# A change to a kernel

A Trainium2 kernel in raw Bass. Each change is traced through the code before it is run; then its result is given, and at the end why.

## The inputs

From the reference program:

~~~python
kernel_name = 'mk_gnn_resnorm_d2_gnn_r16_fe69d6'
_drawn_inputs = setup_inputs
def setup_inputs(seed: int=0):
    np.random.seed(seed)
    _w = jnp.asarray
    def _rec_inputs():
        import jax
        import jax.numpy as jnp
        _gk = jax.random.key(seed)
        x = -0.0004402 + 1 * jax.random.normal(jax.random.fold_in(_gk, 1), (6250, 16), jnp.float32)
        src = jax.random.randint(jax.random.fold_in(_gk, 2), (200000,), 0, 6250, jnp.int32)
        dst = jax.random.randint(jax.random.fold_in(_gk, 3), (200000,), 0, 6250, jnp.int32)
        _o = jnp.argsort(dst, stable=True)
        src = src[_o]
        dst = dst[_o]
        edge_attr_16 = -3.57403e-05 + 0.999761 * jax.random.normal(jax.random.fold_in(_gk, 12), (200000, 16), jnp.float32)
        return (x, src, dst, edge_attr_16)
    x, src, dst, edge_attr_16 = _rec_inputs()
    def _L0_gnn_setup():
        import jax, jax.numpy as jnp
        import numpy as np
        N_NODES = 1875
        N_EDGES = 18750
        IN_FEATS = 16
        OUT_FEATS = 16
        EDGE_DIM = 16
        key = jax.random.key(seed)
        ks = jax.random.split(key, 8)
        feat = jax.random.normal(ks[0], (N_NODES, IN_FEATS), dtype=jnp.float32)
        efeat = jax.random.normal(ks[1], (N_EDGES, EDGE_DIM), dtype=jnp.float32)
        W_msg = jax.random.normal(ks[2], (EDGE_DIM, IN_FEATS * OUT_FEATS), dtype=jnp.float32) * 0.1
        b_msg = jnp.zeros((IN_FEATS * OUT_FEATS,), dtype=jnp.float32)
        W_attn = jax.random.normal(ks[3], (EDGE_DIM, IN_FEATS * OUT_FEATS), dtype=jnp.float32) * 0.1
        b_attn = jnp.zeros((IN_FEATS * OUT_FEATS,), dtype=jnp.float32)
        src = jax.random.randint(ks[4], (N_EDGES,), 0, N_NODES, dtype=jnp.int32)
        dst = jax.random.randint(ks[5], (N_EDGES,), 0, N_NODES, dtype=jnp.int32)
        return {'feat': feat, 'efeat': efeat, 'W_msg': W_msg, 'b_msg': b_msg, 'W_attn': W_attn, 'b_attn': b_attn, 'src': src, 'dst': dst}
    _L0_gnn_all = _L0_gnn_setup()
    _L0_gnn_in = {k: v for k, v in _L0_gnn_all.items() if k in ('W_msg', 'b_msg', 'W_attn', 'b_attn')}
    del _L0_gnn_all
    def _L1_gnn_setup():
        import jax, jax.numpy as jnp
        import numpy as np
        N_NODES = 6250
        N_EDGES = 200000
        D_FEAT = 16
        key = jax.random.key(seed)
        k1, k2, k3 = jax.random.split(key, 3)
        x = jax.random.normal(k1, (N_NODES, D_FEAT), dtype=jnp.float32)
        edge_index = jax.random.randint(k2, (2, N_EDGES), 0, N_NODES, dtype=jnp.int64)
        edge_attr = jax.random.normal(k3, (N_EDGES, D_FEAT), dtype=jnp.float32)
        return {'x': x, 'edge_index': edge_index, 'edge_attr': edge_attr}
    _L1_gnn_all = _L1_gnn_setup()
    _L1_gnn_in = {k: v for k, v in _L1_gnn_all.items() if k in ()}
    del _L1_gnn_all
    return {'x': x, 'src': src, 'dst': dst, 'edge_attr_16': edge_attr_16, 'L0_gnn_W_msg': _L0_gnn_in['W_msg'], 'L0_gnn_b_msg': _L0_gnn_in['b_msg'], 'L0_gnn_W_attn': _L0_gnn_in['W_attn'], 'L0_gnn_b_attn': _L0_gnn_in['b_attn']}
def setup_inputs(seed=0):
    import zlib
    import numpy as np
    out = dict(_drawn_inputs(seed))
    spreads = {'L0_gnn_b_msg': (0.0, 0.1), 'L0_gnn_b_attn': (0.0, 0.1)}
    factors = {}
    for name, (base, spread) in spreads.items():
        noise = np.random.default_rng([zlib.crc32(name.encode()), seed]).standard_normal(out[name].shape)
        drawn = base * np.exp(spread * noise) if base else spread * noise
        out[name] = jnp.asarray(drawn.astype(out[name].dtype))
    for name, factor in factors.items():
        out[name] = (out[name] * factor).astype(out[name].dtype)
    return out
~~~

## The kernel

This version passes the check below. Parts that the changes do not touch are left out, as marked.

~~~python
import concourse.bass as bass
from concourse import mybir
from contextlib import ExitStack
import math
N = 6250
E = 200000
L = 8
NC = 49
NP = 128 * NC
EB = 512
NB = 391
EC = 1563
# ... lines 13 to 25 left out
BIG = -1.0e35
NONE = 100000.0
PADS = -1.0e25
LOW = -3.0e38
WIDE = 880.0
NQE = 4
def plan(upto):
    done, t = [-5, -1], 0
    while len(done) < NQ:
        if upto(t + 1) >= min(CH * (len(done) + 1), EC):
            done.append(t)
        else:
            t += 1
    cover = [max(q for q in range(NQ) if done[q] + 5 <= t) for t in range(RC)]
    return upto, {t: q for q, t in enumerate(done)}, cover
FULL = plan(lambda t: min(EC, 64 + 8 * t))
RCAPS = [56, 45, 43, 41, 40, 40, 39, 38, 38, 37, 37, 36, 36, 35, 35, 35, 34, 34, 34, 33, 33, 33, 32, 32, 32, 32, 31, 31, 31,
         30, 30, 30, 30, 29, 29, 29, 28, 28, 28, 27, 27, 26, 26, 25, 25, 24, 23, 22]
RANKS = [1, 2, 3, 4, 5, 0] + list(range(6, NC - 1))
CAPS = [38] + [RCAPS[x] for x in RANKS]
CAND = 8
# ... lines 47 to 53 stand in the diff
NBT = NB + 5
FAKE = 32 * (NP - N)
HALF = [0] + [12 + math.ceil(5.5 * math.sqrt(32 * c)) for c in range(1, NC + 1)]
WLO = max(h - 32 * c for c, h in enumerate(HALF))
CUTC = [1, CAND + 1, 28, NC + 1]
RUNLO = [WLO + 32 * c - HALF[c] for c in CUTC[0:3]]
RUNHI = [WLO + 32 * (c - 1) + HALF[c - 1] for c in CUTC[1:4]]
PART = [sum(c >= x for x in CUTC[1:3]) for c in range(NC + 1)]
BY_ACT = [c for c in range(1, NC + 1) if c % 5 in (2, 4)]
BY_DVE = [c for c in range(1, NC + 1) if c not in BY_ACT]
def sizes(d):
    return min((s for s in ([8] * e + [6] * f for e in range(9) for f in range(4)) if sum(s) == d), key=len)
GRP, FIRST, LAST = [], [], []
for k in range(NC):
    FIRST.append(len(GRP))
    for a, n in enumerate(sizes(DEG[k])):
        GRP.append((k, sum(sizes(DEG[k])[:a]), n, a))
    LAST.append(len(GRP) - 1)
NGR = len(GRP)
PAIR, FROM = [], []
for g in range(NGR):
    FROM.append(len(PAIR))
    PAIR += [(g, 2 * x) for x in range(GRP[g][2] // 2)]
FROM.append(len(PAIR))
RING = 64
AT, OLD, at, held = [], [], 0, []
for g in range(NGR):
    n = GRP[g][2]
# ... lines 82 to 85 left out
    AT.append(at)
    OLD.append(max(over) if over else None)
    at += n
STEPS, MADE, USED, p, c = [], {}, {}, 0, 0
while c < NGR:
    i = len(STEPS)
    cons = c if MADE.get(LAST[GRP[c][0]], i) < i else None
    spare = cons is not None and p < NGR and i % 12 == 6 and c + 1 < NGR and p > LAST[GRP[c + 1][0]]
    prod = p if not spare and p < NGR and (OLD[p] is None or USED.get(OLD[p], i) <= i - 2) else None
    STEPS.append((prod, cons))
    if prod is not None:
        MADE[p] = i
        p += 1
    if cons is not None:
        USED[c] = i
        c += 1
CUTS = [(0, 16), (16, 32), (32, RK1)]
FR = 80
FAT, at = [], 0
for g in range(NGR):
    if at + GRP[g][2] > FR:
        at = 0
    FAT.append(at)
    at += GRP[g][2]
PLACE, PREV = {}, []
# ... lines 111 to 116 stand in the diff
ADDS = [c for p, c in STEPS[-8:] if p is None]
def KEPT(n):
    return (n + 1) // 2
def gnn_kernel(nc, xt, dst, src, ea, eat, es, wc, cst, cst2, out):
    f32, bf16, i32 = mybir.dt.float32, mybir.dt.bfloat16, mybir.dt.int32
    ALU, ACT, AX = mybir.AluOpType, mybir.ActivationFunctionType, mybir.AxisListType
    RECD = nc.dram_tensor("rec_d", [EP, RW], i32, kind="Internal").ap()
    RTD = nc.dram_tensor("rt_d", [NR, 4], f32, kind="Internal").ap()
    NIDD = nc.dram_tensor("nid_d", [NR + 2], f32, kind="Internal").ap()
    E0D = nc.dram_tensor("e0_d", [NR], f32, kind="Internal").ap()
    CND = nc.dram_tensor("cn_d", [NR], f32, kind="Internal").ap()
    MKD = nc.dram_tensor("mk_d", [RC, MW], f32, kind="Internal").ap()
    FLD = nc.dram_tensor("fl_d", [2, RC], f32, kind="Internal").ap()
    FLGD = nc.dram_tensor("flg_d", [RC, L * 128], bf16, kind="Internal").ap()
    YD = nc.dram_tensor("y_d", [NP, 32], f32, kind="Internal").ap()
    DTD = nc.dram_tensor("dt_d", [ZROW + 1, DW], f32, kind="Internal").ap()
    ctx = ExitStack()
    with ctx:
        def sb(name, shape, dt=f32):
            return ctx.enter_context(nc.sbuf_tensor(name, shape, dt))
        def sem(name):
            return ctx.enter_context(nc.semaphore(name))
        AR = sb("AR", [128, ARENA])
# ... lines 140 to 198 left out
        CS = sb("CS", [128, 884])
# ... lines 200 to 297 left out
        XE = reg([128, 17 * sum(xtop)], i32)
# ... lines 299 to 308 left out
        OUTR = reg([128, NC, 32])
# ... lines 310 to 316 left out
        spare = XP[:, max(DEG[MAIN - 1:]):roff[1], :].rearrange("p j k -> p (j k)").bitcast(f32)
# ... lines 318 to 320 left out
        STS = spare[:, 19 * NC:19 * NC + 3 * REST].rearrange("p (x c) -> p x c", c=REST)
        SSI = spare[:, 19 * NC:19 * NC + 3 * REST].bitcast(i32).rearrange("p (x c) -> p x c", c=REST)
        YS = CS[:, 128:128 + 16 * REST].rearrange("p (c w) -> p c w", w=16)
        SQS = YN[:, 0:REST, 0:16]
# ... lines 325 to 329 left out
        RCL = sb("RCL", [128, REST])
# ... lines 331 to 343 left out
        names = """d_cs d_f d_w d_w2 d_sr d_i0 d_ini d_sc0 d_rl d_s1 d_tl d_mkd d_out d_xn d_fl d_fg d_lr d_fx
            v_hm v_ev v_x1 v_x3 v_tot v_id v_hist v_perm v_tab v_low v_M v_sa v_ln v_p v_pc v_q v_blk v_q0 v_e0 v_c a_c d_b0 d_wr d_c2 v_srch v_rr v_tr v_rb v_w v_gi
# ... lines 346 to 348 left out
            g_m g_b d_sc d_x a_sq p_sq p_c p_v v_nrm a_x a_p a_out d_y d_yl d_yz v_xm d_xg v_ys d_ou v_ad""".split()
        S = {n: sem(n) for n in names}
# ... lines 351 to 361 left out
        d_h0 = [sem(f"d_h0_{a}") for a in range(LAST[0] + 1)]
        d_hl = [sem(f"d_hl{a}") for a in range(LAST[NC - 1] - FIRST[NC - 1] + 1)]
# ... lines 364 to 377 left out
        def hg_sem(g):
            k, j0, n, a = GRP[g]
            return d_h0[a] if k == 0 else d_hl[a] if k == NC - 1 else d_h[g % 4]
        def hg_count(g):
            k, j0, n, a = GRP[g]
            if k in (0, NC - 1):
                return 16 * min(n, CAPS[k] - j0)
            return 16 * sum(min(GRP[h][2], CAPS[GRP[h][0]] - GRP[h][1]) for h in range(FIRST[1], g + 1) if h % 4 == g % 4)
        def em(g, lo=0, hi=None):
            hi = GRP[g][2] if hi is None else hi
            return EMR[:, 512 * (AT[g] + lo):512 * (AT[g] + hi)]
        def feat(g, lo=0, hi=None):
            k, j0, n, a = GRP[g]
            hi = n if hi is None else hi
            return HGF[:, 16 * (FAT[g] + lo):16 * (FAT[g] + hi)]
# ... lines 393 to 399 left out
        def twice(x):
            return x.unsqueeze(2).broadcast_to([128, x.shape[1], 2, 16])
        block = ctx.enter_context(nc.Block())
        @block.sync
        def _(sp):
# ... lines 405 to 417 left out
            sp.dma_start(YD.rearrange("(p c) w -> p c w", c=NC), OUTR[:, :, :]).then_inc(S["d_yz"], 16)
# ... lines 419 to 423 left out
            for k, part in enumerate((0, 0, 0, 1, 1, 2)):
# ... lines 425 to 431 left out
            def regular():
                sp.wait_ge(S["d_y"], 16 * MAIN)
# ... lines 434 to 439 left out
                sp.dma_start(out[127 * NC:N, :].unsqueeze(0), XNN[127:128, 0:N - 127 * NC, :]).then_inc(S["d_out"], 16)
                sp.wait_ge(S["d_out"], 48)
                sp.wait_ge(S["d_ou"], 16 * REST)
            def general():
# ... lines 444 to 475 left out
                def mask(t):
# ... lines 477 to 479 left out
                    sp.dma_start(MK[:, t % 3, :], MKD[t:t + 1, :].broadcast_to([128, MW])).then_inc(d_mk[t % 3], 16)
# ... lines 481 to 491 left out
                def masks(t, nt, pace):
# ... lines 493 to 499 left out
                    if t == 4:
                        sp.wait_ge(S["v_tr"], 12)
                        for h in range(2):
                            for k in range(2):
                                sp.dma_start(FLD[k, 120 * h:120 * h + 120].unsqueeze(1), FLT[:, h, k:k + 1])\
                                  .then_inc(S["d_fl"], 16)
                    if t == 6:
                        sp.wait_ge(S["d_fl"], 64)
                        for h in range(2):
                            for k in range(2):
                                sp.dma_start(FLG2[:, k, h, :], FLD[k:k + 1, :].broadcast_to([128, RC])).then_inc(S["d_fg"], 16)
                    if t == 8:
                        sp.dma_start(tiles[:, NS:RC, :], DI[:, :].unsqueeze(1).broadcast_to([128, RC - NS, DW])).then_inc(S["d_ini"], 16)
# ... lines 513 to 530 left out
                sp.dma_start(out[127 * NC:N, :].unsqueeze(0), Y2[127:128, 0:N - 127 * NC, :]).then_inc(S["d_out"], 16)
# ... lines 532 to 534 left out
        def _(g):
# ... lines 536 to 547 left out
            g.memset(OUTR[:, :, :], 0.0).then_inc(S["g_m"], 1)
# ... lines 549 to 552 left out
            def run_of(x):
                g.indirect_dma_start(WRUN[x][:, :], None, dst.unsqueeze(1), bass.IndirectOffsetOnAxis(ap=RI[:, x:x + 1], axis=0))\
# ... lines 555 to 558 left out
            g.indirect_dma_start(SRC0[:, :], None, src.unsqueeze(1), bass.IndirectOffsetOnAxis(ap=R0[:, 0:1], axis=0)).then_inc(S["d_b0"], 16)
            run_of(2)
            g.wait_ge(S["g_m"], 6)
            def gather(k, h):
                j0, n = GRP[h][1:3]
                if h - 4 >= FIRST[1]:
                    g.wait_ge(hg_sem(h - 4), hg_count(h - 4))
                for j in range(j0, min(j0 + n, CAPS[k])):
                    user = PREV[FROM[h] + (j - j0) // 2]
                    if (j - j0) % 2 == 0 and user >= 0:
                        g.wait_ge(S["v_mult"], user + 1)
                    at = xoff[k % 3] + 17 * j
                    node = SRC0[:, j:j + 1] if k == 0 else XE[:, at:at + 1]
                    g.indirect_dma_start(feat(h, j - j0, j - j0 + 1), None, xt,
                                         bass.IndirectOffsetOnAxis(ap=node, axis=0)).then_inc(hg_sem(h), 16)
            def edges_of(k, start):
                lo = xoff[k % 3]
                g.indirect_dma_start(XE[:, lo:lo + 17 * DEG[k]], None, es,
                                     bass.IndirectOffsetOnAxis(ap=start, axis=0)).then_inc(d_xe[k % 3], 16)
            g.wait_ge(S["d_b0"], 32)
            gather(0, 0)
            edges_of(0, R0[:, 0:1])
            for h in range(1, LAST[0] + 1):
                gather(0, h)
            g.wait_ge(S["v_tab"], 1)
            edges_of(1, E0I[:, 1:2])
            g.wait_ge(d_xe[1], 16)
            gather(1, FIRST[1])
            def regular():
                def runs_of(k):
                    if k >= 3:
# ... lines 590 to 604 stand in the diff
                    g.wait_ge(S["a_out"], k + 1)
                    g.wait_ge(S["v_sa"], k + 1)
                    g.indirect_dma_start(YD, bass.IndirectOffsetOnAxis(ap=NODE[:, k:k + 1], axis=0), OUTR[:, k, :], None)\
                     .then_inc(S["d_y"], 16)
                for k in range(1, NC):
                    feats(k)
                    if 5 <= k < MAIN + 5:
                        results(k - 5)
                for k in range(MAIN, NC):
                    g.indirect_dma_start(YS[:, k - MAIN, :], None, xt, bass.IndirectOffsetOnAxis(ap=NODE[:, k:k + 1], axis=0))\
                     .then_inc(S["d_xg"], 16)
                done = [0]
                def then(i):
                    done[0] += 1
                    i.then_inc(S["g_b"], 1)
                    g.wait_ge(S["g_b"], done[0])
                then(g.memset(MH[:, :], -0.5))
                def norm(lo, hi):
                    y, q = YS[:, lo:hi, :], SQS[:, lo:hi, :]
                    s0, s1, s2 = STS[:, 0, lo:hi], STS[:, 1, lo:hi], STS[:, 2, lo:hi]
                    def row_sums(z):
                        then(g.tensor_tensor(q[:, :, 0:8], z[:, :, 0:8], z[:, :, 8:16], ALU.add))
                        then(g.tensor_tensor(q[:, :, 0:4], q[:, :, 0:4], q[:, :, 4:8], ALU.add))
                        then(g.tensor_tensor(q[:, :, 0:2], q[:, :, 0:2], q[:, :, 2:4], ALU.add))
                        then(g.tensor_tensor(s0, q[:, :, 0], q[:, :, 1], ALU.add))
                    row_sums(y)
                    then(g.tensor_scalar(s0, s0, -1.0 / 16, None, ALU.mult))
                    then(g.tensor_tensor(y, y, s0.unsqueeze(2).broadcast_to([128, hi - lo, 16]), ALU.add))
                    then(g.tensor_tensor(q, y, y, ALU.mult))
                    row_sums(q)
                    then(g.tensor_scalar(s1, s0, 1.0 / 16, 1.0e-5, ALU.mult, ALU.add))
                    then(g.tensor_tensor(s2, s1, MH[:, 0:1].broadcast_to([128, hi - lo]), ALU.pow))
                    then(g.tensor_tensor(y, y, s2.unsqueeze(2).broadcast_to([128, hi - lo, 16]), ALU.mult))
# ... lines 638 to 645 stand in the diff
                        then(g.tensor_tensor(YS[:, lo:hi, :], YS[:, lo:hi, :], OUTR[:, MAIN + lo:MAIN + hi, 0:16], ALU.add))
                        norm(lo, hi)
                        then(g.tensor_tensor(YS[:, lo:hi, :], YS[:, lo:hi, :], means[:, lo:hi, :], ALU.add))
                        norm(lo, hi)
                    else:
                        g.wait_ge(S["v_ys"], 1)
                    if b == 0:
                        g.wait_ge(S["d_out"], 48)
                    for x in range(lo, hi):
                        g.indirect_dma_start(out, bass.IndirectOffsetOnAxis(ap=NODE[:, MAIN + x:MAIN + x + 1], axis=0), YS[:, x, :], None)\
                         .then_inc(S["d_ou"], 16)
            def general():
                for c in range(50):
                    g.wait_ge(S["v_q"], c // 5 + 1)
                    if c >= 8:
                        g.wait_ge(S["v_blk"], c - 7)
                    g.indirect_dma_start(BF[:, c % 8, :], None, dv,
                                         bass.IndirectOffsetOnAxis(ap=QI[:, c:c + 1], axis=0)).then_inc(d_bl[c % 8], 16)
                g.wait_ge(S["v_srch"], 1)
                g.memset(M1[:, :], -1.0).then_inc(S["g_b"], 1)
# ... lines 666 to 693 left out
                g.dma_start(NIDD[0:1].unsqueeze(0), SENT[:, 0:1]).then_inc(S["d_s1"], 16)
                g.dma_start(NIDD[NR + 1:NR + 2].unsqueeze(0), SENT[:, 1:2]).then_inc(S["d_s1"], 16)
# ... lines 696 to 708 left out
                def rows(t, cover):
# ... lines 710 to 712 left out
                    if t >= 4:
                        g.wait_ge(S["p_T"], t - 3)
                        g.wait_ge(S["v_hm"], t - 3)
# ... lines 716 to 738 left out
        def _(a):
# ... lines 740 to 753 left out
            def counts(lo, hi):
                for x in range(lo, hi):
# ... lines 756 to 761 left out
                    a.activation(JKA[:, x % 2, 0:2 * HALF[c]], WRUN[PART[c]][:, at:at + 2 * HALF[c]], ACT.Sign, bias=NB05[:, c:c + 1],
# ... lines 763 to 770 left out
            def regular():
                def evac(g):
                    n = GRP[g][2]
# ... lines 774 to 777 left out
                def sums(k):
                    a.wait_ge(S["p_g"], LAST[k] + 1)
# ... lines 780 to 782 left out
                def result(k):
                    a.wait_ge(S["v_fin"], k + 1)
                    a.activation(OUTR[:, k, 0:16], FT2[:, k % 2, :], ACT.Copy, scale=POS[:, k:k + 1]).then_inc(S["a_out"], 1)
                def weights(g):
                    k, j0, n, x = GRP[g]
                    return em(g).rearrange("p (x a o) -> p x a o", a=2, o=16)[:, :, 0, :], 8 * n, CM[:, 1, k:k + 1]
                def half(w):
                    return EXP[:, 0:16 * w].rearrange("p (x o) -> p x o", o=16)
                def first(k):
                    d = DEG[k]
                    a.wait_ge(S["v_ev"], k + 1)
                    if k >= 2:
                        a.wait_ge(S["p_T"], LAST[k - 2] + 1)
                    a.activation(part(k, 99, 100)[:, 1:d, :], VLD[:, 1:d].unsqueeze(2), ACT.Relu, bias=1.0, scale=-1.0).then_inc(S["a_p"], 1)
# ... lines 797 to 800 left out
                def second(k):
                    a.wait_ge(S["v_x1"], k + 1)
                    if k >= 2:
                        a.wait_ge(S["p_T"], LAST[k - 2] + 1)
                    a.activation(part(k, 0, 96).rearrange("p j (x w) -> p j x w", x=2)[:, :, :, 16:32], twice(upper(RM[:, 0:DEG[k], :])),
                                 ACT.Copy).then_inc(S["a_p"], 1)
                a.wait_ge(S["g_m"], 6)
                first(0)
                second(0)
                evac(0)
                evac(1)
                for i in range(NST + 1):
                    p, c = STEPS[i] if i < len(STEPS) else (None, None)
                    for k in range(1, NC):
                        if p == FIRST[k] - 4:
                            first(k)
                        if p == FIRST[k] - 3:
                            second(k)
                    if i - 2 in FINS:
                        sums(FINS[i - 2])
                    if c is not None:
# ... lines 822 to 830 stand in the diff
                        a.activation(half(w), x[:, 0:w, :], ACT.Exp, bias=shift).then_inc(S["a_x"], 1)
                        a.wait_ge(S["a_x"], 2 * c + 1)
                        a.activation(x, x, ACT.Exp, bias=shift).then_inc(S["a_exp"], 1)
                    if c is not None and c not in ADDS:
                        a.wait_ge(S["a_exp"], c + 1)
                        a.wait_ge(S["v_gm"], 2 * c + 1)
                        a.activation(half(w), x[:, w:2 * w, :], ACT.Copy).then_inc(S["a_x"], 1)
                    if p is not None and p + 2 < NGR:
                        evac(p + 2)
                    if FINS.get(i - 4, NC) < NC - 2:
                        result(FINS[i - 4])
                lo, hi = BATCH[1]
                for x in range(2):
                    a.wait_ge(S["v_var"], x + 1)
                    a.activation(STS[:, 2, lo:hi], STS[:, 1, lo:hi], ACT.Sqrt).then_inc(S["a_z"], 1)
            def general():
                a.wait_ge(S["v_srch"], 1)
                def evac(t):
                    a.wait_ge(S["p_T"], t + 1)
                    if t >= 3:
                        a.wait_ge(S["p_W"], 4 * (t - 3) + 4)
                    a.activation(LT[0:48, t % 3, :], PTB[0:48, :], ACT.Copy).then_inc(S["a_T"], 1)
                def same(t):
                    a.wait_ge(d_mk[t % 3], 16 * (t // 3 + 1))
                    a.activation(UA[:, :], MK[:, t % 3, 0:128], ACT.Abs, bias=NID[:, t:t + 1], scale=-1.0)\
                     .then_inc(S["a_u"], 1)
                    a.wait_ge(S["a_u"], 2 * t + 1)
                    a.activation(U[:, t % 4, :], UA[:, :], ACT.Relu, bias=1.0, scale=-1.0).then_inc(S["a_u"], 1)
                    a.wait_ge(S["a_u"], 2 * t + 2)
                a.wait_ge(S["g_b"], 8)
                def product(t, j):
                    a.wait_ge(S["v_hm"], t + 1)
# ... lines 863 to 873 left out
                def weights(t, nt, pace):
                    if t + 2 < nt:
                        evac(t + 2)
                    if t + 1 < nt:
                        same(t + 1)
                        product(t + 1, 2)
                    if t >= 2:
                        sums(t - 2)
                    if t + 1 < nt:
                        product(t + 1, 3)
                    if t < nt:
                        a.wait_ge(S["v_scan"], 2 * t + 2)
                        a.activation(MC[:, t, :].rearrange("p (h k) -> p h k", k=2),
                                     MT[:, t % 2, :].rearrange("p (h r) -> p h r", r=128)[:, :, 0:128:127], ACT.Copy)\
                         .then_inc(S["a_mc"], 1)
                        v = EM[:, t % 3, :].rearrange("p (x a o) -> p x a o", a=2, o=16)[:, :, 0, :]
                        a.wait_ge(S["v_sub"], 2 * t + 2)
                        a.activation(v, v, ACT.Exp).then_inc(S["a_exp"], 1)
# ... lines 892 to 896 left out
                runs(weights, lambda nt: sums(nt - 1))
                for k in range(4):
                    a.wait_ge(S["v_ex"], k + 1)
                    a.activation(SCR[8 + k], SCR[4 + k], ACT.Exp).then_inc(S["a_ex"], 1)
# ... lines 901 to 903 left out
                for g in range(NG):
# ... lines 905 to 913 left out
                    a.activation(RR, LN, ACT.Exp, scale=-1.0).then_inc(S["a_r"], 1)
# ... lines 915 to 919 left out
        def _(pe):
# ... lines 921 to 954 left out
            def regular():
# ... lines 956 to 959 left out
                def T(g):
                    k, j0, n, a = GRP[g]
# ... lines 962 to 965 left out
                    for j in range(n):
                        i = pe.transpose(PTB[0:K, 128 * j:128 * j + 128], part(k, 0, K)[:, j0 + j, :], IDB[:, :])
# ... lines 968 to 978 left out
                def gsum(g, lo, hi):
                    k, j0, n, a = GRP[g]
# ... lines 981 to 983 left out
                    for j in range(lo, min(hi, n)):
                        if j == 0:
                            if a == 0 and k >= 1:
                                pe.wait_ge(S["a_dn"], k)
                            if g in ADDS:
                                pe.wait_ge(S["a_x"], 2 * g + 1)
# ... lines 990 to 998 left out
                        i = pe.matmul(PDR, IDN, x, start=(a == 0 and j == 0),
                                      stop=(g == LAST[k] and j == n - 1))
# ... lines 1001 to 1006 left out
                for i in range(NST):
                    p, c = STEPS[i] if i < len(STEPS) else (None, None)
                    nx = STEPS[i + 1][0] if i + 1 < len(STEPS) else None
                    old = STEPS[i - 1][1] if 1 <= i <= len(STEPS) else None
                    ahead = [(p, x) for x in range(2, GRP[p][2] // 2)] if p is not None else []
                    ahead += [(nx, 0), (nx, 1)] if nx is not None else []
                    for x in range(4):
# ... lines 1014 to 1017 left out
                        if x == 1 and p is not None and p + 2 < NGR:
                            T(p + 2)
            def general():
# ... lines 1021 to 1028 left out
                for h in range(2):
                    for k, a in enumerate((TN[:, :, 1:129], TE, TC)):
# ... lines 1031 to 1119 left out
        def _(v):
            chain = [0]
            lk = ctx.enter_context(nc.semaphore("v_link"))
            def link(i):
                chain[0] += 1
                i.then_inc(lk, 1)
                v.wait_ge(lk, chain[0])
# ... lines 1127 to 1144 left out
            def counts(part):
                v.wait_ge(d_wr[part], 16)
                for x, c in enumerate(BY_DVE):
# ... lines 1148 to 1156 left out
            v.wait_ge(S["v_c"], sum(c <= CAND for c in BY_DVE))
            v.wait_ge(S["a_c"], sum(c <= CAND for c in BY_ACT))
# ... lines 1159 to 1195 left out
            link(v.tensor_tensor(OH, DGC[:, :].unsqueeze(1).broadcast_to([128, HB, RK1]),
                                 IOTA[:, LOB:LOB + HB].unsqueeze(2).broadcast_to([128, HB, RK1]), ALU.is_equal))
            ohf, cumf = (x.rearrange("p b c -> p (b c)") for x in (OH, CUM))
            link(v.tensor_tensor_scan(cumf, ohf, LASTP[:, 0:1].broadcast_to([128, HB * RK1]), 0.0, ALU.add, ALU.max))
# ... lines 1200 to 1218 left out
            link(v.tensor_tensor(CUM, CUM, BASE.unsqueeze(2).broadcast_to([128, HB, RK1]), ALU.add))
# ... lines 1220 to 1227 left out
            def onehot(c0, c1):
                m = c1 - c0
                v.tensor_tensor(OHQ[:, c0:c1, :], QFR[:, c0:c1].unsqueeze(2).broadcast_to([128, m, 128]),
                                IOTA.unsqueeze(1).broadcast_to([128, m, 128]), ALU.is_equal)
                link(v.tensor_tensor(OHK[:, c0:c1, :], KF[:, c0:c1].unsqueeze(2).broadcast_to([128, m, NC]),
                                     RPOS.unsqueeze(1).broadcast_to([128, m, NC]), ALU.is_equal))
                for x, val in enumerate((PK, FE1)):
                    i = v.tensor_tensor(RH[:, c0:c1, x, :], OHK[:, c0:c1, :],
                                        val[:, c0:c1].unsqueeze(2).broadcast_to([128, m, NC]), ALU.mult)
# ... lines 1237 to 1248 left out
            link(v.tensor_tensor(JK[:, 128:128 + HB], SUF[:, :], CAPB, ALU.is_gt))
            link(v.tensor_reduce(VIO[:, :], JK[:, 128:128 + HB], AX.X, ALU.add))
            v.wait_ge(S["p_v"], 1)
            link(v.tensor_reduce(WV[:, :], PX[0:1, 2, :].rearrange("p (x q) -> p x q", x=4), AX.X, ALU.max))
            link(v.tensor_scalar(WID[:, 1:2], WV[:, 1:2], 1.0, WID[:, 2:3], ALU.max, ALU.mult))
            link(v.scalar_tensor_tensor(WID[:, 3:4], WV[:, 0:1], 1.0, WID[:, 1:2], ALU.add, ALU.mult))
            link(v.scalar_tensor_tensor(VIO[0:1, :], WID[:, 3:4], WIDE, VIO[0:1, :], ALU.is_gt, ALU.add))
            link(v.tensor_tensor(VIO[0:1, :], VIO[0:1, :], WV[:, 2:3], ALU.add))
            v.tensor_tensor(TOT[:, :], VIO[0:1, :], WV[:, 3:4], ALU.add).then_inc(S["v_tot"], 1)
            common = chain[0]
            def regular():
                v.memset(XP[:, :, 96:99], 1.0).then_inc(S["v_xm"], 1)
                v.memset(XP[:, 0:roff[1] + 1:roff[1], 99], 0.0).then_inc(S["v_xm"], 1)
                link(v.tensor_copy(PKI, PDN[:, 0:NC]))
                link(v.tensor_scalar(DGI, PKI, 63, None, ALU.bitwise_and))
                link(v.tensor_copy(DEGR, DGI))
                link(v.tensor_copy(DEGR[:, 0:1], SELD[:, :]))
                link(v.tensor_scalar(NODE, PKI, 6, None, ALU.logical_shift_right))
                link(v.tensor_copy(NODE[:, 0:1], SELN[:, :]))
                v.tensor_scalar(POS, DEGR, 0.0, None, ALU.is_gt)
# ... lines 1269 to 1275 stand in the diff
                    link(v.tensor_scalar(FLR2[:, k % 3, 0:d], VLD[:, 0:d], LOW, 1.0, ALU.mult, ALU.add))
                    v.wait_ge(d_xe[k % 3], 16 * (k // 3 + 1))
                    v.tensor_tensor(edge(k), edge(k), VLD[:, 0:d].unsqueeze(2).broadcast_to([128, d, 16]), ALU.mult)\
                     .then_inc(S["v_ev"], 1)
                def diff(k):
                    v.wait_ge(S["v_ev"], k + 1)
                    if k >= 1:
                        v.wait_ge(S["a_p"], 4 * k)
                    v.tensor_tensor(RM[:, 0:DEG[k], :], edge(k), upper(edge(k)), ALU.subtract).then_inc(S["v_x1"], 1)
                def low(k):
                    v.wait_ge(S["v_x1"], k + 1)
                    if k >= 2:
# ... lines 1288 to 1306 stand in the diff
                    w = PAIRS[s % 2].rearrange("p j (i c) -> p (j i) c", c=32)
                    hb = feat(g, j, j + 2).unsqueeze(2).broadcast_to([128, 32, 32])
                    x = s - FROM[FIRST[k]]
                    v.tensor_tensor_reduce(em(g, j, j + 2).rearrange("p (x c) -> p x c", c=32), w, hb, 1.0, LOW, ALU.mult, ALU.max,
                                           accum_out=MXC[:, k % 2, x:x + 1]).then_inc(S["v_mult"], 1)
                def collapse(k):
                    n = FROM[LAST[k] + 1] - FROM[FIRST[k]]
                    v.wait_ge(S["v_mult"], FROM[LAST[k] + 1])
                    link(v.tensor_reduce(CM[:, 0, k:k + 1], MXC[:, k % 2, 0:n], AX.X, ALU.max))
                    v.tensor_scalar(CM[:, 1, k:k + 1], CM[:, 0, k:k + 1], -1.0, None, ALU.mult).then_inc(S["v_M"], 1)
                def gm(g, h):
                    w = 8 * GRP[g][2]
                    v.wait_ge(S["a_x"], 2 * g + 1 + h)
                    x = em(g).rearrange("p (x a o) -> p x a o", a=2, o=16)[:, w * h:w * h + w, :, :]
                    e = x[:, :, 0, :] if g in ADDS else EXP[:, 0:16 * w].rearrange("p (x o) -> p x o", o=16)
                    v.tensor_tensor(x[:, :, 1, :], x[:, :, 1, :], e, ALU.mult).then_inc(S["v_gm"], 1)
                def pairs(g):
                    half = GRP[g][2] // 2
                    keep = KEPT(half)
                    v.wait_ge(S["a_x"], 2 * g + 2)
                    v.wait_ge(S["v_gm"], 2 * g + 2)
                    sums = em(g, half, 2 * half - keep)
                    v.tensor_tensor(sums, sums, em(g, half + keep, 2 * half), ALU.add).then_inc(S["v_ad"], 1)
                def mean(k):
                    v.wait_ge(S["v_ev"], k + 1)
                    v.tensor_reduce(OUTR[:, k, 16:32], edge(k).rearrange("p j i -> p i j"), AX.X, ALU.add).then_inc(S["v_sa"], 1)
                def weigh(k):
                    v.wait_ge(S["a_dn"], k + 1)
                    if k >= 2:
                        v.wait_ge(S["a_out"], k - 1)
# ... lines 1337 to 1340 left out
                def wide(z):
                    return z.unsqueeze(2).broadcast_to([128, z.shape[1], 16])
# ... lines 1343 to 1352 left out
                def norm(x):
                    if x == 0:
                        link(v.tensor_reduce(STN[:, 0, :], XNN, AX.X, ALU.add))
                    if x == 1:
                        link(v.scalar_tensor_tensor(XNN, wide(STN[:, 0, :]), -1.0 / 16, XNN, ALU.mult, ALU.add))
# ... lines 1358 to 1363 left out
                    if x == 5:
                        return v.tensor_tensor(XNN, XNN, wide(STN[:, 2, :]), ALU.mult)
                def main(x):
                    if x == 0:
                        link(v.tensor_scalar(RCG, DG[:, :], 1.0, None, ALU.max))
                        link(v.reciprocal(RCG, RCG))
                        link(v.tensor_scalar(RCL[:, :], DEGR[:, MAIN:NC], 1.0, None, ALU.max))
                        link(v.reciprocal(RCL[:, :], RCL[:, :]))
                        v.wait_ge(S["d_xn"], 16)
                        v.wait_ge(S["d_yl"], 16)
                        link(v.tensor_tensor(XNN, XNN, YN[:, :, 0:16], ALU.add))
                    if 1 <= x < 6:
                        norm(x - 1)
                    if x == 6:
                        link(norm(5))
                        link(v.tensor_tensor(YN[:, :, 16:32], YN[:, :, 16:32], wide(RCG), ALU.mult))
                    if x == 7:
                        link(v.tensor_tensor(XNN, XNN, YN[:, :, 16:32], ALU.add))
                    if 8 <= x < 13:
                        norm(x - 8)
                    if x == 13:
                        norm(5).then_inc(S["v_ln"], 1)
                def joined(k):
# ... lines 1387 to 1394 stand in the diff
                def centre(lo, hi):
                    y = YS[:, lo:hi, :]
                    link(v.tensor_reduce(STS[:, 0, lo:hi], y, AX.X, ALU.add))
                    link(v.scalar_tensor_tensor(y, wide(STS[:, 0, lo:hi]), -1.0 / 16, y, ALU.mult, ALU.add))
                    link(v.tensor_tensor(SQS[:, lo:hi, :], y, y, ALU.mult))
                def added(lo, hi):
                    link(v.tensor_tensor(YS[:, lo:hi, :], YS[:, lo:hi, :], OUTR[:, MAIN + lo:MAIN + hi, 16:32], ALU.add))
                def last_batch():
                    lo, hi = BATCH[1]
                    st = STS[:, :, lo:hi]
                    for x in range(2):
                        centre(lo, hi)
                        spread(SQS[:, lo:hi, :], st).then_inc(S["v_var"], 1)
                        v.wait_ge(S["a_z"], x + 1)
                        link(v.reciprocal(STS[:, 0, lo:hi], STS[:, 2, lo:hi]))
                        i = v.tensor_tensor(YS[:, lo:hi, :], YS[:, lo:hi, :], wide(STS[:, 0, lo:hi]), ALU.mult)
                        if x == 0:
                            link(i)
                            added(lo, hi)
                    i.then_inc(S["v_ys"], 1)
                valid(0)
# ... lines 1416 to 1422 stand in the diff
                    ahead = [FROM[p] + x for x in range(GRP[p][2] // 2)] if p is not None else []
                    for s in ahead[0:2]:
                        mult(s)
                    if c is not None:
                        gm(c, 0)
                    for s in ahead[2:4]:
                        mult(s)
                    if p is not None and p == LAST[GRP[p][0]]:
                        collapse(GRP[p][0])
                    if c is not None:
                        gm(c, 1)
# ... lines 1434 to 1440 stand in the diff
                                valid(k)
                            if p == FIRST[k] - 5:
                                diff(k)
                            if p == FIRST[k] - 4:
                                low(k)
                            if p == FIRST[k] - 3:
                                mean(k)
                    if i - 3 in FINS:
                        weigh(FINS[i - 3])
                        if FINS[i - 3] >= NC - 2:
                            joined(FINS[i - 3])
                    if 0 <= i - NORMS < 14:
                        main(i - NORMS)
                last_batch()
            def general():
                chain[0] = common
                for b in range(2):
                    v.wait_ge(d_xe[b], 16)
                for h in range(LAST[0] + 1):
                    v.wait_ge(hg_sem(h), hg_count(h))
                v.wait_ge(hg_sem(FIRST[1]), 16 * GRP[FIRST[1]][2])
# ... lines 1462 to 1534 left out
                link(v.tensor_tensor(F5[:, :, :], F4[:, :, :], CY[:, :].unsqueeze(2).broadcast_to([128, 4, RC]), ALU.max))
# ... lines 1536 to 1565 left out
                for h in range(2):
                    v.wait_ge(S["p_t"], 3 * h + 3)
                    b = (PMB, PDN)[h]
                    for k, a in enumerate((NID, E0, CNT)):
                        v.tensor_copy(a[:, 120 * h:120 * h + 120], b[:, 128 * k:128 * k + 120]).then_inc(S["v_tr"], 1)
                v.wait_ge(S["v_tr"], 18)
                link(v.tensor_tensor(INV[:, :, :], IO8.unsqueeze(1).broadcast_to([128, RC, L]),
                                     CNT[:, :].unsqueeze(2).broadcast_to([128, RC, L]), ALU.is_ge))
# ... lines 1574 to 1577 left out
                def feat(t):
                    if t >= 2:
                        v.wait_ge(S["a_m"], 2 * t - 2)
                    v.wait_ge(d_rec[t % 4], 16 * (t // 4 + 1))
                    h = REC[:, t % 4, :].rearrange("p (j w) -> p j w", w=RW)[:, :, 48:64]
                    v.tensor_tensor(HM[:, t % 2, :].rearrange("p (j k) -> p j k", k=16), h,
                                    FLO[:, t, :].unsqueeze(2).broadcast_to([128, L, 16]), ALU.max).then_inc(S["v_hm"], 1)
                def edges(t):
# ... lines 1586 to 1588 left out
                    v.tensor_tensor(EV[:, t % 3, :].rearrange("p (j k) -> p j k", k=16), ef,
                                    VAL[:, t, :].unsqueeze(2).broadcast_to([128, L, 16]), ALU.mult).then_inc(S["v_ev"], 1)
                feat(0)
                edges(0)
                def mult(t, k):
                    v.wait_ge(S["p_W"], 4 * t + k + 1)
                    w = PW[:, 2 * (k % 2):2 * (k % 2) + 2, :].rearrange("p j (i c) -> p (j i) c", c=32)
                    hb = HM[:, t % 2, 32 * k:32 * k + 32].unsqueeze(2).broadcast_to([128, 32, 32])
                    v.tensor_tensor(EM[:, t % 3, 1024 * k:1024 * k + 1024].rearrange("p (x c) -> p x c", c=32), w, hb,
                                    ALU.mult).then_inc(S["v_mult"], 1)
                def sub(t, h):
                    x = EM[:, t % 3, 2048 * h:2048 * h + 2048].rearrange("p (j i a o) -> p j i a o", j=L // 2, a=2, o=16)
                    mb = PMB[:, 256:512].rearrange("p (i o) -> p i o", o=16)
                    v.tensor_tensor(x[:, :, :, 0, :], x[:, :, :, 0, :], mb.unsqueeze(1).broadcast_to([128, L // 2, 16, 16]),
                                    ALU.subtract).then_inc(S["v_sub"], 1)
                def scans(t, nt, pace):
                    b, e = t % 3, t % 2
                    if t < nt:
                        if t >= 3:
                            v.wait_ge(S["p_sum"], t - 2)
                        v.wait_ge(S["v_hm"], t + 1)
# ... lines 1610 to 1612 left out
                    if t < nt:
# ... lines 1614 to 1626 left out
                        if t + 1 < nt:
                            feat(t + 1)
# ... lines 1629 to 1710 left out
                def bc(a):
                    return a.unsqueeze(2).broadcast_to([128, NC, 16])
# ... lines 1713 to 1730 left out
def kernel(**inputs):
# ... lines 1732 to 1759 left out
    cst[:, 820:884] = [128 * sum(c >= d for c in RCAPS) for d in range(BINS)]
# ... lines 1761 to 1774 left out
    for name, a in (("xt", xt), ("dst", dstp), ("src", srcp), ("ea", eap), ("eat", eat), ("es", es), ("wc", wc), ("cst", cst), ("cst2", cst2)):
        a = np.ascontiguousarray(a)
        arrays[f"in_{name}"] = a
        args.append(nc.dram_tensor(f"in_{name}", a.shape, mybir.dt.from_np(a.dtype), kind="ExternalInput").ap())
# ... lines 1779 to 1782 left out
~~~

## The check

Each version is built for the chip and then run in the instruction-level simulator with its race detector on. The run must end, and the outputs must be finite and agree with the reference within bounds. A version can fail by a data race, a semaphore race, a deadlock, NaN or inf, wrong values, a read of memory that it has not written, or a refusal by the build. The simulator fills memory that was never written with NaN and refuses most reads of bytes that still belong to an earlier tile.

## Change 1, to the kernel above

~~~diff
--- before.py
+++ after.py
@@ -47,7 +47,7 @@
 RK1 = NC - 1
 MAIN = NC - 13
 REST = NC - MAIN
-BATCH = [(0, REST - 2), (REST - 2, REST)]
+BATCH = [(0, REST - 4), (REST - 4, REST)]
 DEG = [c + c % 2 for c in CAPS]
 BINS = 64
 LOB, HB = 21, 26
@@ -111,6 +111,14 @@
 for g, j in PAIR:
     PREV.append(PLACE.get(FAT[g] + j, -1))
     PLACE[FAT[g] + j] = FROM[g] + j // 2
+LATE = 34
+SEGS = [[g] for g in range(LAST[0] + 1)]
+for g in range(LAST[0] + 1, NGR):
+    if GRP[g][0] < LATE and g > FIRST[GRP[g][0]] and FAT[g] > FAT[g - 1]:
+        SEGS[-1].append(g)
+    else:
+        SEGS.append([g])
+HMS = [x + 1 for x, seg in enumerate(SEGS) for g in seg]
 FINS = {USED[LAST[k]]: k for k in range(NC)}
 NST = len(STEPS) + 4
 NORMS = [p for p, c in STEPS].index(FIRST[MAIN + 4] + 2)
@@ -590,15 +598,16 @@
                         g.wait_ge(S["v_x1"], k - 2)
                         g.wait_ge(S["v_sa"], k - 2)
                         g.wait_ge(S["a_p"], 4 * (k - 3) + 3)
-                        if k == 3:
-                            for h in range(LAST[0] + 1):
-                                g.wait_ge(hg_sem(h), hg_count(h))
+                        for h in range(FIRST[k - 3], LAST[k - 3] + 1):
+                            g.wait_ge(hg_sem(h), hg_count(h))
                     edges_of(k, E0I[:, k:k + 1])
                 def feats(k):
                     g.wait_ge(d_xe[k % 3], 16 * (k // 3 + 1))
                     for h in range(FIRST[k] + (k == 1), LAST[k] + 1):
-                        if h == FIRST[k] + 1 and k + 1 < NC:
-                            runs_of(k + 1)
+                        if h == FIRST[k] + 1 and k == 1:
+                            runs_of(2)
+                        if h == FIRST[k] + 1 and k + 2 < NC:
+                            runs_of(k + 2)
                         gather(k, h)
                 g.wait_ge(S["d_yz"], 16)
                 def results(k):
@@ -638,8 +647,8 @@
                 g.wait_ge(S["d_xg"], 16 * REST)
                 g.wait_ge(S["v_sa"], NC)
                 g.wait_ge(S["v_ln"], 1)
-                means = OUTR[:, MAIN:NC - 2, 16:32]
-                then(g.tensor_tensor(means, means, RCL[:, 0:REST - 2].unsqueeze(2).broadcast_to([128, REST - 2, 16]), ALU.mult))
+                means = OUTR[:, MAIN:NC - 4, 16:32]
+                then(g.tensor_tensor(means, means, RCL[:, 0:REST - 4].unsqueeze(2).broadcast_to([128, REST - 4, 16]), ALU.mult))
                 for b, (lo, hi) in enumerate(BATCH):
                     if hi < REST:
                         g.wait_ge(S["a_out"], MAIN + hi)
@@ -822,9 +831,11 @@
                         x, w, shift = weights(c)
                         a.wait_ge(S["v_M"], GRP[c][0] + 1)
                     if c in ADDS:
-                        for h in range(2):
-                            y = x[:, w * h:w * h + w, :]
-                            a.activation(y, y, ACT.Exp, bias=shift).then_inc(S["a_x"], 1)
+                        for q in range(c, NGR) if c == FIRST[NC - 1] else [c] if c < FIRST[NC - 1] else []:
+                            x, w, shift = weights(q)
+                            for h in range(2):
+                                y = x[:, w * h:w * h + w, :]
+                                a.activation(y, y, ACT.Exp, bias=shift).then_inc(S["a_x"], 1)
                     elif c is not None:
                         if c >= 1:
                             a.wait_ge(S["v_gm"], 2 * c)
@@ -1269,7 +1280,7 @@
                 def valid(k):
                     d = DEG[k]
                     if k >= 3:
-                        v.wait_ge(S["v_hm"], LAST[k - 3] + 1)
+                        v.wait_ge(S["v_hm"], HMS[LAST[k - 3]])
                     if k >= 1:
                         v.wait_ge(S["a_p"], 4 * (k - 1) + 1)
                     link(v.tensor_scalar(VLD[:, 0:d], IOTA[:, 0:d], DEGR[:, k:k + 1], None, ALU.is_lt))
@@ -1288,19 +1299,21 @@
                         v.wait_ge(S["p_T"], LAST[k - 2] + 1)
                     x = RM[:, 0:DEG[k], :]
                     v.tensor_tensor(part(k, 32, 48), x, upper(x), ALU.subtract).then_inc(S["v_x3"], 1)
-                def floors(g):
-                    k, j0, n, a = GRP[g]
-                    v.wait_ge(hg_sem(g), hg_count(g))
-                    if g == FIRST[k]:
+                def floors(lo, hi):
+                    k, j0 = GRP[lo][0:2]
+                    for g in range(lo, hi):
+                        v.wait_ge(hg_sem(g), hg_count(g))
+                    if lo == FIRST[k]:
                         v.wait_ge(S["v_ev"], k + 1)
-                    h = feat(g).rearrange("p (j i) -> p j i", i=16)
+                    n = sum(GRP[g][2] for g in range(lo, hi))
+                    h = feat(lo, 0, n).rearrange("p (j i) -> p j i", i=16)
                     v.tensor_tensor(h, h, FLR2[:, k % 3, j0:j0 + n].unsqueeze(2).broadcast_to([128, n, 16]), ALU.max)\
                      .then_inc(S["v_hm"], 1)
                 def mult(s):
                     g, j = PAIR[s]
                     k = GRP[g][0]
                     if j == 0:
-                        v.wait_ge(S["v_hm"], g + 1)
+                        v.wait_ge(S["v_hm"], HMS[g])
                         if OLD[g] is not None:
                             v.wait_ge(S["p_g"], OLD[g] + 1)
                     v.wait_ge(S["p_W"], s + 1)
@@ -1387,8 +1400,11 @@
                     if k == NC - 2:
                         v.wait_ge(S["d_xg"], 16 * REST)
                         v.wait_ge(S["v_sa"], NC)
-                        means = OUTR[:, NC - 2:NC, 16:32]
-                        link(v.tensor_tensor(means, means, wide(RCL[:, REST - 2:REST]), ALU.mult))
+                        means = OUTR[:, NC - 4:NC, 16:32]
+                        link(v.tensor_tensor(means, means, wide(RCL[:, REST - 4:REST]), ALU.mult))
+                        v.wait_ge(S["a_out"], NC - 2)
+                        y = YS[:, REST - 4:REST - 2, :]
+                        link(v.tensor_tensor(y, y, OUTR[:, NC - 4:NC - 2, 0:16], ALU.add))
                     v.wait_ge(S["v_fin"], k + 1)
                     link(v.scalar_tensor_tensor(YS[:, k - MAIN, :], FT2[:, k % 2, :], POS[:, k:k + 1], YS[:, k - MAIN, :],
                                                 ALU.mult, ALU.add))
@@ -1416,7 +1432,7 @@
                 diff(0)
                 low(0)
                 mean(0)
-                floors(0)
+                floors(0, 1)
                 for i in range(NST):
                     p, c = STEPS[i] if i < len(STEPS) else (None, None)
                     nx = STEPS[i + 1][0] if i + 1 < len(STEPS) else None
@@ -1434,7 +1450,13 @@
                         if c in ADDS:
                             pairs(c)
                     if nx is not None:
-                        floors(nx)
+                        k = GRP[nx][0]
+                        if k == 0 or k >= LATE:
+                            floors(nx, nx + 1)
+                        elif nx == FIRST[k]:
+                            for seg in SEGS:
+                                if GRP[seg[0]][0] == k:
+                                    floors(seg[0], seg[-1] + 1)
                     if p is not None:
                         for k in range(1, NC):
                             if p == max(FIRST[k] - 6, 0):
~~~

### Trace

1. Hunks in order.
 - `BATCH` becomes `[(0, 9), (9, 13)]` (NC = 49, MAIN = 36, REST = 13).
 - New `LATE`, `SEGS`, `HMS`: group-to-segment tables counted on `v_hm`.
 - Pool `runs_of`/`feats`: index fetch two ranks ahead instead of one; `hg_sem` waits for rank k-3 at every k. Touches XE slot k%3 and `d_xe`.
 - Pool `means`: OUTR and RCL, 9 ranks instead of 11.
 - ACT `ADDS`: all exps of rank 48 are issued at its first group (EMR, `a_x`).
 - DVE `valid`: `v_hm` threshold through `HMS`.
 - DVE `floors(lo, hi)` and `mult`: HGF, `v_hm`.
 - DVE `joined`: `means` for 4 ranks, and an add for ranks 45 and 46.
 - DVE loop: one floors call per segment when `nx == FIRST[k]`.

2. Segment contiguity. DEG starts 38, 46, 44, 42, 40, 40, 56. Rank 0 has groups 0..4 with FAT 0, 8, 16, 24, 32. Rank 1 has groups 5..10: 38, 46, 54, 62, 70, and the last (6 columns) would reach 84 > 80, so it wraps to 0. `FAT[g] > FAT[g - 1]` therefore gives segments [5..9] and [10]. Within a segment `at` only grows by the group size, so `feat(lo, 0, n)` with n = 40 covers columns 38..78 exactly, and `FLR2[..., j0:j0 + n]` matches because `j0` accumulates the same sizes. A merged write over a hole or a foreign slot is not possible.

3. Counting on `v_hm`. `HMS` gives groups 0..4 the values 1..5, groups 5..9 the value 6 and group 10 the value 7. DVE emits `floors(0, 1)`, then groups 1..4 singly, then at `nx == 5` both segments of rank 1 in order. Ranks from 34 are singletons, emitted at their own `nx`. The order agrees with `SEGS`, so `mult`'s wait on `HMS[g]` means its own segment has been floored. `valid(k)` needs rank k-3's last segment. It runs at p = FIRST[k]-6; for late ranks of three groups, LAST[k-3] = FIRST[k]-7, already issued. For early ranks the whole rank was done at its start.

4. Can the merged floors deadlock? It waits for every gather of rank k in the step just before the one that produces FIRST[k], while `gather` waits `S["v_mult"], user + 1` for the ring's previous user. The widest rank takes 56 columns, and a wrap wastes at most 6, so 62 < 80: no previous user lies in rank k itself. All users are in groups up to FIRST[k]-1, and their mults (`ahead[0:2]`, `ahead[2:4]`) stand before the floors, in that same step or an earlier one. For group 10 the user is group 0. Thus the gathers never wait on a later DVE instruction. Their mults wait on `p_W`; PE's W work follows T and the PTB evacuation rather than floors in the printed lines.

5. Pool queue order ahead of those gathers. `feats(1)` issues `runs_of(2)` and `runs_of(3)` at h = 6; `runs_of(3)` waits `v_x1` ≥ 1, `v_sa` ≥ 1, `a_p` ≥ 3 and rank 0's gathers. `diff(0)` and `mean(0)` are before the DVE loop, and `first(0)`/`second(0)` before the ACT loop. For middle k = 20, `runs_of(22)` waits for rank 19: `mean(19)` at p = FIRST[19]-3, `first(19)`/`second(19)` at -4 and -3, all well before FIRST[20]-1. The last fetch is `runs_of(48)` at k = 46. `results(k - 6)` precedes gathers of rank k in the queue, just as for the first group earlier. Every wait points to earlier steps.

6. XE overwrite: who still reads slot (k-1)%3 when `edges_of(k + 2)` writes? DVE readers are closed by `v_x1` and `v_sa`, ACT by `a_p`, and the gathers reading indices by `for h in range(FIRST[k - 3], LAST[k - 3] + 1)`. The Trainium skill's DMA page says only the full increment means a transfer is complete, so waiting each group's full `hg_count` is what makes this sound.

7. Could those extra waits be a semaphore race? `d_h[g % 4]` gets group h+4 only after Pool waited for `hg_count(h)`. Hence partial counts of a later group cannot satisfy an earlier group's wait; a repeated wait is already met. `d_xe[(k + 2) % 3]` likewise gets k+2 only after `valid(k-1)` consumed k-1, which `v_x1` proves, and from k = 2 on Pool's own `feats(k-1)` wait is earlier in its queue.

8. HGF hazards with larger floors. Gather into a slot waits for its last mult; floors wait for all the segment's gathers; mult waits for floors. An odd CAPS leaves one ungathered padding column per rank, but its even partner's gather waits for that pair's old mult, so the padding write also follows it. Its initial fill is in lines left out and is not altered.

9. ACT exps of rank 48. CAPS[48] = 22, groups [8, 8, 6], c = NGR-3..NGR-1. They can be consumed only after p = NGR-1 was made, so their three steps have p None and all lie in ADDS. At c = FIRST[48] the code issues 6 activations with `a_x` from 2c+1 to 2c+6; later c give `[]`. Are the em data there? `v_M` ≥ 49 comes from `collapse(48)`, which waits `v_mult` ≥ FROM[LAST[48]+1], so all of rank 48 is written. `gm`, `pairs` and PE wait 2g+1 or 2g+2, whose order is unchanged; DVE cannot touch these weights before. Each element is exponentiated once. Earlier ADDS groups keep `[c]`.

10. The batch split. ACT gives `result` for ranks below 47, so `a_out` reaches 47. Pool batch 0 (x 0..8, ranks 36..44) waits `a_out` ≥ 45 and adds OUTR[36:45]. Ranks 45 and 46 now lie in batch 1: `joined(47)` waits `d_xg` full and `a_out` ≥ 47, then adds `OUTR[:, 45:47, 0:16]` to YS[9:11] under `link`; ranks 47 and 48 add FT2 themselves. Means: Pool scales 36..44 by RCL[0:9], DVE 45..48 by RCL[9:13], each once. `added(9, 13)` reads the latter.

11. Does that DVE wait hang? `joined(47)` is at FINS[47]+3, at least FINS[46]+6, while ACT's `result(46)` is at FINS[46]+4, needing `weigh(46)` at FINS[46]+3. The bundled exps may precede it, but they need only `collapse(48)`, earlier. YS, STS and SQS slices 0:9 and 9:13 are disjoint between Pool and DVE; Pool waits `v_ln` before using SQS inside YN, and DVE uses it after `main(13)`. RCL is linked in `main(0)`, ahead of both. `last_batch` and ACT's Sqrt take their 4 columns from `BATCH[1]`. All the operands are SBUF, legal for Pool and DVE.

12. Weighing. No tested place fails. The riskiest new access is the earlier `edges_of(k + 2)` over XE, closed by the `hg_sem`/`hg_count` loop together with `v_x1`, `v_sa` and `a_p`; the riskiest wait is the whole-rank floors, closed by 62 < 80 and the mults placed before it. Left-out lines could hold another `v_hm` consumer, though none is printed in the regular path. The forecast is that the version passes.

Verdict before the run: it passes the check (chance of passing: 88 in 100).

### Result

The version passed the check.

## Why change 1 passed

A near version failed with a data race:

~~~text
RaceCondition: Single-core race (core 0)
WRITE(AR) without proper synchronization with prior op READ(AR) that updates d_h0 to 16, but this WRITE only waited on d_h0 >= 0. The current op is SDMA packets on SWDGE queue 0 (qPoolDynamic) engines 0,1,2,3,4,5,6,7,8,9,10,11,12,13,14,15 (#100 on engine 0).
Prior Instruction I-3003 :  PL DMACopy out=[dt.float32@AR_set+992:[[47824, 128], [1, 16]]] in=[dt.float32@in_xt_set:[[16, 12500], [1, 16]], dt.int32@AR_set+2640:[[47824, 128], [1, 1]], R[Pool_last_index_3001]] queue=qPoolDynamic mode=Copy oob_is_err=True cce_op=AluOpType.bypass single_packet=False ant_dge_precooked=False  update:S[d_h0]+=16
[cut]
~~~

From that version to this one:

~~~diff
--- before.py
+++ after.py
@@ -599,7 +599,6 @@
                         g.wait_ge(S["v_sa"], k - 2)
                         g.wait_ge(S["a_p"], 4 * (k - 3) + 3)
-                        if k == 3:
-                            for h in range(LAST[0] + 1):
-                                g.wait_ge(hg_sem(h), hg_count(h))
+                        for h in range(FIRST[k - 3], LAST[k - 3] + 1):
+                            g.wait_ge(hg_sem(h), hg_count(h))
                     edges_of(k, E0I[:, k:k + 1])
                 def feats(k):
~~~

Fetching two ranks ahead makes `edges_of(k + 2)` overwrite XE slot `(k - 1) % 3`. The gathers of rank k-1, just issued, read their index operands from that slot. DVE and ACT readers are covered by `v_x1`, `v_sa` and `a_p`, but none of these shows that a gather has finished reading. The new loop `for h in range(FIRST[k - 3], LAST[k - 3] + 1)` waits for each gather group's full count.

The near version kept that wait only for `k == 3`. At `runs_of(4)`, inside `feats(2)`, group 11 had been gathered. Its `h - 4` wait covers group 7, leaving groups 8, 9 and 10 of rank 1 unwaited. Group 8 is the first on `d_h[0]`, which fits "only waited on d_h0 >= 0". Its FAT is 62, and 62 × 16 = 992 matches the message's output offset if HGF opens the arena (layout left out). The message does not name the writer's source; likely it is `edges_of(4)`.

Before the change the fetch ran one rank ahead. The `h - 4` wait then covered groups from FIRST[1] up to FIRST[k]-4, and every rank has at least three groups, so from k = 3 on rank k-2 was finished; rank 0's gathers had the `k == 3` loop. The ordering rule comes from the message and from the DMA page's full-increment rule.

The trace in hindsight. The forecast was right. Step 6 decided it: it asked who still reads the slot and closed the gathers with the `hg_sem`/`hg_count` loop. It did not show that the `h - 4` chain alone leaves three groups open, which the near run shows. Step 4 rested on left-out lines for what PE waits on before `p_W`, step 8 for the padding column's initial fill, and step 12 left open another `v_hm` consumer. The pass settles these for the simulator's run only; the chip is not run.

To carry over. When an index prefetch is moved one rank earlier in a rotating buffer, recount which gathers still read the slot being overwritten, and check that each one's full completion count is waited for; a compute semaphore whose engine had not waited for those gathers does not cover the DMA's index reads.
